# A change to a kernel

A Trainium2 kernel in raw Bass. Each change is traced through the code before it is run; then its result is given, and at the end why.

## The inputs

From the reference program:

~~~python
kernel_name = 'mk_gps_d1_gnn_r32_c95ee0'
~~~

The reference program's inputs, by name, type and shape:

~~~text
x: float32 [625, 256]
src: int32 [20000]
dst: int32 [20000]
L0_gnn_Wq: float32 [256, 256]
L0_gnn_bq: float32 [256]
L0_gnn_Wk: float32 [256, 256]
L0_gnn_bk: float32 [256]
L0_gnn_Wv: float32 [256, 256]
L0_gnn_bv: float32 [256]
L0_gnn_Wskip: float32 [256, 256]
L0_gnn_bskip: float32 [256]
L0_gnn_gamma: float32 [256]
L0_gnn_beta_ln: float32 [256]
L0_mix_w_qkv: float32 [1536, 256]
L0_mix_w_out: float32 [256, 512]
L0_mix_b_out: float32 [256]
L0_ffn_ln1_w: float32 [256]
L0_ffn_ln2_w: float32 [256]
L0_ffn_wq: float32 [256, 256]
L0_ffn_wk: float32 [128, 256]
L0_ffn_wv: float32 [128, 256]
L0_ffn_wo: float32 [256, 256]
L0_ffn_router_w: float32 [8, 256]
L0_ffn_w1: float32 [8, 682, 256]
L0_ffn_w2: float32 [8, 256, 682]
L0_ffn_w3: float32 [8, 682, 256]
~~~

## The kernel

This version passes the check below. Parts that the changes do not touch are left out, as marked.

~~~python
import numpy as np
import concourse.bass as bass
from concourse import mybir
from contextlib import ExitStack
fp32 = mybir.dt.float32
bf16 = mybir.dt.bfloat16
fp16 = mybir.dt.float16
i32 = mybir.dt.int32
u32 = mybir.dt.uint32
ALU = mybir.AluOpType
ACT = mybir.ActivationFunctionType
AX = mybir.AxisListType
N, D = 625, 256
NT, TP = 5, 125
KC = D // 128
# ... lines 16 to 23 stand in the diff
HH = HID // 2
# ... lines 25 to 28 left out
EPS = 1e-5
EPS_RMS = 1e-6
BIG = 1e30
def build(nc, x, edge_groups, edge_src, edge_dst, w_gnn, b_gnn_qk, b_gnn_vs, w_mix_kv, w_mix_q,
# ... lines 33 to 37 left out
    with ctx:
        def sb(name, shape, dt=fp32):
            return ctx.enter_context(nc.sbuf_tensor(name, shape, dt))
        def sem(name):
            return ctx.enter_context(nc.semaphore(name))
        W13 = sb("W13", [128, NE, KC, 2 * HID])
        W2 = sb("W2", [128, NE, 2 * HC, D])
        w2_flat = W2[:, :, :, :].rearrange("p e k d -> p (e k d)")
        kvc = w2_flat[:, 0:5120].rearrange("p (i n) -> p i n", i=NT)
        wgnn = w2_flat[:, 5120:7168].rearrange("p (k n) -> p k n", k=KC)
        wkv = w2_flat[:, 7168:9216].rearrange("p (k n) -> p k n", k=KC)
        wmq = w2_flat[:, 9216:10240].rearrange("p (e n) -> p e n", e=4)
        wmo = w2_flat[:, 10240:11264].rearrange("p (e n) -> p e n", e=4)
        M1 = w2_flat[:, 11264:12288].rearrange("p (e n) -> p e n", e=4)
        NLATE = 5
        late_flat = W13[:, NE - NLATE:NE, :, :].rearrange("p e k n -> p (e k n)")
        VS = late_flat[0:TP, 0:2560].rearrange("p (i n) -> p i n", i=NT)
        gqkT = late_flat[:, 2560:5060].rearrange("p (m n) -> p m n", m=4)
# ... lines 56 to 62 stand in the diff
        zrow = late_flat[:, 12565:12821]
        rowv = late_flat[0:TP, 12821:13589].rearrange("p (k n) -> p k n", k=3)
        gamma, beta, bout = (rowv[:, k, :] for k in range(3))
        CM = sb("CM", [128, 4352])
        AT = CM[0:TP, 0:1250].rearrange("p (u j n) -> p u j n", u=2, j=NT)
# ... lines 68 to 71 left out
        zero16 = CM[:, 3926:4182].bitcast(fp16)
        xblk = CM[:, 0:512].rearrange("p (u n) -> p u n", u=2)
        xTb = CM[:, 512:1024].rearrange("p (u k n) -> p u k n", u=2, k=KC)
        gb = CM[:, 1024:1024 + 4 * HH].rearrange("p (u j n) -> p u j n", u=2, j=2)
# ... lines 76 to 93 stand in the diff
        dsti = ER[0:TP, 1120:1280].bitcast(i32)
        srci = ER[0:TP, 1280:1440].bitcast(i32)
        iota16 = ER[0:TP, 1440:1756].bitcast(fp16)[:, 0:N]
        xnT = sb("xnT", [128, KC, N])
        xn = sb("xn", [TP, NT, D])
        x1 = sb("x1", [TP, NT, D])
        hrow = sb("hrow", [TP, NT, D])
# ... lines 101 to 107 left out
        ident = cf[:, 0:128]
# ... lines 109 to 114 left out
        causal = cbf[0:TP, 384:384 + TP]
# ... lines 116 to 123 stand in the diff
        rkv = sb("rkv", [TP, NT, 8])
        gmm = sb("gmm", [NG, 2])
        crow = sb("crow", [1, 512])
        rr = sb("rr", [1, 920])
# ... lines 128 to 130 left out
        rd = sb("rd", [TP, 4])
        mn2 = sb("mn2", [TP, 20])
        den2 = sb("den2", [TP, 20])
        rt = sb("rt", [TP, 864])
        rti = sb("rti", [TP, 64], u32)
        blki = sb("blki", [1, 32], i32)
        ps = ctx.enter_context(nc.psum_tensor("ps", [128, 8, 512], fp32))
        def flat(b, n=1024):
            return ps[:, b:b + (n + 511) // 512, :].rearrange("p b n -> p (b n)")[:, 0:n]
        ld_x, ld_const, ld_edges, ld_gnn, ld_mix, ld_ffn, ld_rows = (
            sem(n) for n in ("ld_x", "ld_const", "ld_edges", "ld_gnn", "ld_mix", "ld_ffn", "ld_rows"))
        ld_w, ld_late, xg_zeroed = sem("ld_w"), sem("ld_late"), sem("xg_zeroed")
        link_dve, link_pool = sem("link_dve"), sem("link_pool")
# ... lines 144 to 164 stand in the diff
        qkv_used = sem("qkv_used")
        S2_ps, max2_done, exp2_done, ET_ps, ET_done, AV2_done, y_done, O2_used = (
            sem(n) for n in ("S2_ps", "max2_done", "exp2_done", "ET_ps", "ET_done", "AV2_done",
                             "y_done", "O2_used"))
        yT_ps, yT_done, wo_ps, x2_done = (sem(n) for n in ("yT_ps", "yT_done", "wo_ps", "x2_done"))
        ms3, r3, flat_done, flatT_ps, flatT_done, logit_ps = (
            sem(n) for n in ("ms3", "r3", "flat_done", "flatT_ps", "flatT_done", "logit_ps"))
        rmax_done, rexp_done, sel_done, rank_ps, blk_done, slot_done, scattered = (
            sem(n) for n in ("rmax_done", "rexp_done", "sel_done", "rank_ps", "blk_done", "slot_done",
                             "scattered"))
        xblk_ld = [sem("xblk_ld0"), sem("xblk_ld1")]
        y_stored, last_y_stored, y_free = sem("y_stored"), sem("last_y_stored"), sem("y_free")
        mxT_ps, mxT_done, ab_ps, silu_done, g_done, gT_ps, gT_copied, y_ps, y_copied = (
            sem(n) for n in ("mxT_ps", "mxT_done", "ab_ps", "silu_done", "g_done", "gT_ps",
# ... lines 179 to 184 stand in the diff
            sp.dma_start(X, x.rearrange("(i p) c -> p i c", p=TP)).then_inc(ld_x, 16)
            sp.dma_start(cf[:, :], c_f32).then_inc(ld_const, 16)
            sp.dma_start(edgesg, edge_groups).then_inc(ld_edges, 16)
            sp.dma_start(crow[:, :], c_row).then_inc(ld_edges, 16)
            sp.dma_start(dsti, edge_dst).then_inc(ld_edges, 16)
            sp.dma_start(srci, edge_src).then_inc(ld_edges, 16)
            sp.dma_start(iota16, c_iota.partition_broadcast(TP)).then_inc(ld_edges, 16)
# ... lines 192 to 194 left out
            sp.dma_start(wkv, w_mix_kv).then_inc(ld_mix, 16)
            sp.dma_start(wmq, w_mix_q).then_inc(ld_mix, 16)
            sp.dma_start(wmo, w_mix_out).then_inc(ld_mix, 16)
# ... lines 198 to 201 left out
            sp.dma_start(wqkv, w_ffn_qkv).then_inc(ld_ffn, 16)
# ... lines 203 to 215 stand in the diff
                    sp.dma_start(W2[:, e, HC * j:HC * j + 2, :],
# ... lines 217 to 220 left out
            sp.wait_ge(var2, 1)
# ... lines 222 to 237 left out
        def _(pool):
            steps = [0]
            def link(ins):
                steps[0] += 1
                ins.then_inc(link_pool, 1)
                pool.wait_ge(link_pool, steps[0])
            nc.gpsimd.memset(powm[:, :], -0.5).then_inc(consts_set, 1)
            nc.gpsimd.memset(zero16, 0.0).then_inc(consts_set, 1)
            nc.gpsimd.memset(zrow, 0.0).then_inc(consts_set, 1)
# ... lines 247 to 271 stand in the diff
                for i in range(NT):
                    nc.gpsimd.indirect_dma_start(
                        xg, bass.IndirectOffsetOnAxis(rti[:, 40 + 5 * k + i:41 + 5 * k + i], 0),
                        hrow[:, i, :], None).then_inc(scattered, 16)
# ... lines 276 to 292 left out
        def _(act):
            for i in range(NT):
                act.wait_ge(xnT_ps, i + 1)
                nc.scalar.copy(xnT[:, :, i * TP:(i + 1) * TP],
                               ps[:, i % 2, 0:256].rearrange("p (k n) -> p k n", k=KC)[:, :, 0:TP]).then_inc(xnT_done, 1)
            act.wait_ge(bq_scaled, 1)
            for j in range(8):
                m, (a, b) = j // 2, HALVES[j % 2]
# ... lines 301 to 324 stand in the diff
                    act.wait_ge(AV_done, n - 1)
                nc.scalar.copy(AT[:, n % 2, :, :],
                               flat(4)[0:TP, 0:640].rearrange("p (j n) -> p j n", j=NT)[:, :, 0:TP]).then_inc(AT_done, 1)
            for n in range(20):
                act.wait_ge(S_used, n + 1)
                nc.scalar.activation(E[:, n % 3, :], E[:, n % 3, :], ACT.Exp,
# ... lines 331 to 336 stand in the diff
            nc.scalar.activation(VS[:, :, D:512], VS[:, :, D:512], ACT.Gelu).then_inc(gelu_done, 1)
# ... lines 338 to 366 left out
            for n in range(20):
# ... lines 368 to 372 left out
                nc.scalar.activation(E[:, n % 3, 0:w], flat(2 * (n % 2))[0:TP, 0:w], ACT.Exp,
                                     bias=mn2[:, n:n + 1], scale=1.0,
                                     accum_out=den2[:, n:n + 1]).then_inc(exp2_done, 1)
# ... lines 376 to 416 left out
        def _(pe):
# ... lines 418 to 423 left out
            for i in range(NT):
                pe.wait_ge(xn_done, i + 1)
# ... lines 426 to 431 stand in the diff
                m, (a, b) = j // 2, HALVES[j % 2]
                if j >= 4:
                    pe.wait_ge(qk_done, j - 3)
                for k in range(KC):
# ... lines 436 to 512 stand in the diff
                pe.wait_ge(A_done, n + 1)
# ... lines 514 to 519 left out
            for n in range(20):
# ... lines 521 to 524 left out
                for a, b in ((0, 512), (512, N)):
                    ins = nc.tensor.matmul(flat(2 * (n % 2))[0:TP, a:b], gqkT[r:r + 64, h // 2, i * TP:(i + 1) * TP],
                                           gqkT[r:r + 64, 2 + h // 2, a:b], start=True, stop=True)
# ... lines 528 to 539 stand in the diff
            gnn_AV(17)
            gnn_T(19)
            gnn_AV(18)
# ... lines 543 to 548 stand in the diff
                    pe.wait_ge(hT_done, i - 1)
                two_transposes(i % 2, hrow[:, i, :]).then_inc(hT_ps, 1)
# ... lines 551 to 603 left out
            for n in range(20):
# ... lines 605 to 612 left out
                for a, b in zip(edges, edges[1:]):
                    b1 = min(b, 512)
                    last = b == w
# ... lines 616 to 721 left out
        def _(dve):
            steps = [0]
            def link(ins):
                steps[0] += 1
                ins.then_inc(link_dve, 1)
                dve.wait_ge(link_dve, steps[0])
            def stats(src):
                for i in range(NT):
                    ins = nc.vector.bn_stats(st[:, i, :], src[:, i, :])
                link(ins)
# ... lines 732 to 738 stand in the diff
            nc.vector.tensor_reduce(gmm[:, 0:1], edgesg, AX.X, ALU.min)
            nc.vector.tensor_reduce(gmm[:, 1:2], edgesg, AX.X, ALU.max).then_inc(gmm_done, 1)
            dve.wait_ge(rstd1, 1)
            for i in range(NT):
                nc.vector.tensor_scalar(xn[:, i, :], X[:, i, :], mv[:, i, 0:1], rstd[:, i:i + 1],
                                        ALU.subtract, ALU.mult).then_inc(xn_done, 1)
            nc.vector.tensor_copy(srcf, srci)
            link(nc.vector.tensor_copy(dstf, dsti))
# ... lines 747 to 768 stand in the diff
            link(nc.vector.tensor_reduce(rr[:, 705:710], r3_, AX.X, ALU.max))
            link(nc.vector.tensor_scalar(rr[:, 710:715], rr[:, 700:705], -1.0, float(NG), ALU.mult, ALU.add))
            link(nc.vector.tensor_scalar(rr[:, 710:715], rr[:, 710:715], float(NG - 1), None, ALU.min))
            link(nc.vector.tensor_scalar(rr[:, 715:720], rr[:, 710:715], 1.0, None, ALU.add))
            link(nc.vector.tensor_tensor(rr[:, 715:720], rr[:, 715:720], rr[:, 705:710], ALU.max))
# ... lines 774 to 822 stand in the diff
                                               scalar=0.0, op0=ALU.mult, op1=ALU.add,
                                               accum_out=den[:, n:n + 1]).then_inc(A_done, 1)
            def gnn_out(i):
                dve.wait_ge(A_done, 4 * i + 4)
# ... lines 827 to 839 stand in the diff
                if n >= 3:
                    dve.wait_ge(AT_ps, n - 2)
                nc.vector.tensor_tensor_reduce(out=E[:, n % 3, :], in0=flat(2 * (n % 2))[0:TP, 0:N],
                                               in1=edge_mask[:, i, :], scale=1.0, scalar=3e38, op0=ALU.add, op1=ALU.min,
# ... lines 844 to 855 stand in the diff
                ins = nc.vector.scalar_tensor_tensor(out=hrow[:, i, :], in0=VS[:, i, D:512], scalar=mv[:, i, 0:1],
                                                     in1=gamma, op0=ALU.subtract, op1=ALU.mult)
            link(ins)
            for i in range(NT):
# ... lines 860 to 877 stand in the diff
                qk = ps[0:TP, 2 + i % 2, 0:384].rearrange("p (h s c) -> p h s c", h=6, s=2)
# ... lines 879 to 918 left out
            for i in range(NT):
# ... lines 920 to 926 stand in the diff
                                               op0=ALU.mult, op1=ALU.mult).then_inc(flat_done, 1)
# ... lines 928 to 1012 left out
def laid_out(a):
# ... lines 1014 to 1024 left out
    w13 = np.concatenate([a[f + "w1"], a[f + "w3"]], axis=1)
    ident = np.eye(128, dtype=np.float32)
# ... lines 1027 to 1040 left out
    cos, sin = np.cos(freqs), np.sin(freqs)
# ... lines 1042 to 1051 stand in the diff
        x_in=a["x"],
# ... lines 1053 to 1066 left out
        w13=w13.transpose(0, 2, 1).reshape(NE, KC, 128, 2 * HID).transpose(2, 0, 1, 3),
# ... lines 1068 to 1072 left out
        c_row=c_row,
# ... lines 1074 to 1084 left out
~~~

## The check

Each version is built for the chip and then run in the instruction-level simulator with its race detector on. The run must end, and the outputs must be finite and agree with the reference within bounds. A version can fail by a data race, a semaphore race, a deadlock, NaN or inf, wrong values, a read of memory that it has not written, or a refusal by the build. The simulator fills memory that was never written with NaN and refuses most reads of bytes that still belong to an earlier tile.

## Change 1, to the kernel above

~~~diff
--- before.py
+++ after.py
@@ -16,8 +16,9 @@
 H, C = 4, 64
 EDGES = 20000
 ET = EDGES // TP
-EG = 4
+EG = 5
 NG = ET // EG
+SLOTS = 4
 MH = 8
 MI = MH * C
 NE, HID = 8, 682
@@ -56,7 +57,7 @@
         edge_mask = late_flat[:, 5060:6624].bitcast(bf16)[0:TP, 0:3125].rearrange("p (i n) -> p i n", i=NT)
         X = late_flat[0:TP, 6624:7904].rearrange("p (i n) -> p i n", i=NT)
         cnt = late_flat[0:TP, 7904:11029].rearrange("p (i n) -> p i n", i=NT)
-        edgesg = late_flat[0:NG, 7904:8404].bitcast(i32)
+        edgesg = late_flat[0:NG, 7904:7904 + EG * TP].bitcast(i32)
         dbd = late_flat[:, 11029:11541].rearrange("p (e n) -> p e n", e=4)
         bvs = late_flat[0:TP, 11541:12053]
         M2 = late_flat[:, 12053:12565].rearrange("p (k n) -> p k n", k=KC)
@@ -76,18 +77,17 @@
         hTb = CM[:, 2390:2390 + 768].rearrange("p (j k n) -> p j k n", j=2, k=HC)
         yb = CM[:, 3158:3158 + 512].rearrange("p (u n) -> p u n", u=2)
         sl = CM[:, 3670:3670 + 2 * HH].rearrange("p (j n) -> p j n", j=2)
-        RING = sb("RING", [128, 3140])
-        ring16 = RING[:, 0:EG * 384].bitcast(fp16)
-        oh_src = ring16[0:TP, 0:EG * 640].rearrange("p (s n) -> p s n", s=EG)
-        oh_dst = ring16[0:TP, EG * 640:EG * 768].rearrange("p (s n) -> p s n", s=EG)
-        QKT = RING[:, 0:1875].rearrange("p (m n) -> p m n", m=3)
-        Vc = RING[0:TP, 1875:1875 + 640].rearrange("p (i n) -> p i n", i=NT)
-        qkr = RING[0:TP, 2515:2515 + 384]
-        Y1 = RING[0:TP, 0:1280].rearrange("p (i n) -> p i n", i=NT)
-        Y2 = RING[0:TP, 1280:2560].rearrange("p (i n) -> p i n", i=NT)
+        NEARLY = 3
+        ring = W13[:, 0:NEARLY, :, :].rearrange("p e k n -> p (e k n)")[0:TP, 0:SLOTS * EG * 384].bitcast(fp16)
+        ring = ring.rearrange("p (s k n) -> p s k n", s=SLOTS, k=EG)
+        QKV_MEM = sb("QKV_MEM", [128, 3140])
+        QKT = QKV_MEM[:, 0:1875].rearrange("p (m n) -> p m n", m=3)
+        Vc = QKV_MEM[0:TP, 1875:1875 + 640].rearrange("p (i n) -> p i n", i=NT)
+        qkr = QKV_MEM[0:TP, 2515:2515 + 384]
+        Y1 = QKV_MEM[0:TP, 0:1280].rearrange("p (i n) -> p i n", i=NT)
+        Y2 = QKV_MEM[0:TP, 1280:2560].rearrange("p (i n) -> p i n", i=NT)
         ER = sb("ER", [128, 1888])
         E = ER[0:TP, 0:1875].rearrange("p (s n) -> p s n", s=3)
-        sq = ER[0:TP, 0:1024]
         dstf = ER[0:TP, 0:160]
         srcf = ER[0:TP, 160:320]
         dstrel = ER[0:TP, 320:1120].rearrange("p (b t) -> p b t", b=NT)
@@ -116,8 +116,8 @@
         powm = sb("powm", [TP, 80])
         st = sb("st", [TP, NT, 6])
         mv = sb("mv", [TP, NT, 2])
-        v_eps = sb("v_eps", [TP, NT])
-        rstd = sb("rstd", [TP, NT])
+        v_eps = sb("v_eps", [TP, 2 * NT])
+        rstd = sb("rstd", [TP, 2 * NT])
         wmean = sb("wmean", [128, 32])
         ss = sb("ss", [TP, NT, 16])
         ssp = sb("ssp", [TP, NT, 8])
@@ -144,21 +144,20 @@
         consts_set = sem("consts_set")
         var1, rstd1, xn_done, xnT_ps, xnT_done = (
             sem(n) for n in ("var1", "rstd1", "xn_done", "xnT_ps", "xnT_done"))
-        bq_scaled, qk_ps, qk_done, vs_ps, vs_done = (
-            sem(n) for n in ("bq_scaled", "qk_ps", "qk_done", "vs_ps", "vs_done"))
+        bq_scaled, qk_ps, qk_done, vs_ps, vs_copied, vs_done = (
+            sem(n) for n in ("bq_scaled", "qk_ps", "qk_done", "vs_ps", "vs_copied", "vs_done"))
         gmm_done, gmm_ps, range_done = sem("gmm_done"), sem("gmm_ps"), sem("range_done")
         oh_built, oh_used, cnt_ps, cnt_done, mask_done = (
             sem(n) for n in ("oh_built", "oh_used", "cnt_ps", "cnt_done", "mask_done"))
-        wkv_centred, kv_ps, kv_copied, sq_done, sq_used, ssp_done, rkv_done, kv_normed = (
-            sem(n) for n in ("wkv_centred", "kv_ps", "kv_copied", "sq_done", "sq_used", "ssp_done",
-                             "rkv_done", "kv_normed"))
+        wmean_done, wkv_centred, kv_ps, kv_copied, sq_done, kv_normed, mix_ps, mix_used = (
+            sem(n) for n in ("wmean_done", "wkv_centred", "kv_ps", "kv_copied", "sq_done", "kv_normed", "mix_ps",
+                             "mix_used"))
         dots_ps, dbd_done, M1_ps, M1_done, M2_ps, M2_done = (
             sem(n) for n in ("dots_ps", "dbd_done", "M1_ps", "M1_done", "M2_ps", "M2_done"))
         xb_done, S_ps, S_used, exp_done, A_done, AT_ps, AT_done, AV_done, O_used, gelu_done = (
             sem(n) for n in ("xb_done", "S_ps", "S_used", "exp_done", "A_done", "AT_ps", "AT_done",
                              "AV_done", "O_used", "gelu_done"))
-        agg_done, varg, rstdg, var2, r2, ms2, hr = (
-            sem(n) for n in ("agg_done", "varg", "rstdg", "var2", "r2", "ms2", "hr"))
+        agg_done, varg, rstdg, var2, r2 = (sem(n) for n in ("agg_done", "varg", "rstdg", "var2", "r2"))
         h_done, hT_ps, hT_done, qkv_ps, qkr_done, vc_done, qkT_ps, qkT_done, qkr_used = (
             sem(n) for n in ("h_done", "hT_ps", "hT_done", "qkv_ps", "qkr_done", "vc_done", "qkT_ps",
                              "qkT_done", "qkr_used"))
@@ -179,6 +178,7 @@
                              "gT_copied", "y_ps", "y_copied"))
         y_gathered, out_done, out_stored = sem("y_gathered"), sem("out_done"), sem("out_stored")
         block = ctx.enter_context(nc.Block())
+        MIX_OUT = (9, 11, 13, 15, 17)
         HALVES = ((0, 313), (313, 625))
         @block.sync
         def _(sp):
@@ -203,13 +203,16 @@
             sp.dma_start(wo[:, :, :], w_ffn_o).then_inc(ld_ffn, 16)
             sp.dma_start(wr[:, :, :], w_router).then_inc(ld_ffn, 16)
             sp.dma_start(ln1c[:, :], ln1_col).then_inc(ld_ffn, 16)
-            for e in range(NE - NLATE):
+            for e in range(NEARLY, NE - NLATE):
                 sp.dma_start(W13[:, e, :, :], w13[:, e, :, :]).then_inc(ld_w, 16)
             sp.wait_ge(consts_set, 3)
             sp.dma_start(xg.rearrange("(p j) c -> p j c", p=128),
                          zrow.unsqueeze(1).to_broadcast([128, NB, D])).then_inc(xg_zeroed, 16)
             sp.dma_start(yg.rearrange("(p j) c -> p j c", p=128),
                          zrow.unsqueeze(1).to_broadcast([128, MAXB, D])).then_inc(xg_zeroed, 16)
+            sp.wait_ge(cnt_ps, NT)
+            for e in range(NEARLY):
+                sp.dma_start(W13[:, e, :, :], w13[:, e, :, :]).then_inc(ld_w, 16)
             sp.wait_ge(M2_done, 1)
             for e in range(NE):
                 for j in range(2):
@@ -247,25 +250,36 @@
             nc.gpsimd.memset(dbd, 0.0).then_inc(consts_set, 1)
             pool.wait_ge(consts_set, 4)
             pool.wait_ge(var1, 1)
-            nc.gpsimd.tensor_tensor(rstd[:, :], v_eps[:, :], powm[:, 0:NT], ALU.pow).then_inc(rstd1, 1)
+            nc.gpsimd.tensor_tensor(rstd[:, 0:NT], v_eps[:, 0:NT], powm[:, 0:NT], ALU.pow).then_inc(rstd1, 1)
             pool.wait_ge(ld_gnn, 48)
             nc.gpsimd.tensor_scalar(bqk[:, 0:2], bqk[:, 0:2], -1.0 / 8.0, 0.0, ALU.mult, ALU.add).then_inc(bq_scaled, 1)
+            pool.wait_ge(wmean_done, 1)
+            wk3 = wkv.rearrange("p k (h c) -> p (k h) c", c=C)
+            nc.gpsimd.tensor_tensor(wk3, wk3, wmean[:, :].unsqueeze(2).to_broadcast([128, 32, C]),
+                                    ALU.subtract).then_inc(wkv_centred, 1)
+            for i in range(NT):
+                pool.wait_ge(vs_copied, i + 1)
+                nc.gpsimd.tensor_tensor(VS[:, i, :], VS[:, i, :], bvs, ALU.add).then_inc(vs_done, 1)
             pool.wait_ge(ld_rows, 32)
             pool.wait_ge(ld_x, 16)
             link(nc.gpsimd.tensor_tensor(beta, beta, bout, ALU.add))
             for i in range(NT):
                 nc.gpsimd.tensor_tensor(x1[:, i, :], X[:, i, :], beta, ALU.add).then_inc(xb_done, 1)
-            pool.wait_ge(ssp_done, 1)
-            nc.gpsimd.tensor_tensor(rkv[:, :, :].rearrange("p i h -> p (i h)"),
-                                    ssp[:, :, :].rearrange("p i h -> p (i h)"), powm[:, 0:40], ALU.pow).then_inc(rkv_done, 1)
+            pool.wait_ge(sq_done, NT)
+            link(nc.gpsimd.tensor_scalar(ss[:, :, :], ss[:, :, :], 1.0 / C, EPS, ALU.mult, ALU.add))
+            link(nc.gpsimd.tensor_tensor(ssp[:, :, :], ss[:, :, 0:8], ss[:, :, 8:16], ALU.mult))
+            link(nc.gpsimd.tensor_tensor(rkv[:, :, :].rearrange("p i h -> p (i h)"),
+                                         ssp[:, :, :].rearrange("p i h -> p (i h)"), powm[:, 0:40], ALU.pow))
+            for i in range(NT):
+                kk = kvc[0:TP, i, 0:512].rearrange("p (h c) -> p h c", c=C)
+                nc.gpsimd.tensor_tensor(kk, kk, rkv[:, i, :].unsqueeze(2).to_broadcast([TP, MH, C]),
+                                        ALU.mult).then_inc(kv_normed, 1)
             pool.wait_ge(varg, 1)
-            nc.gpsimd.tensor_tensor(rstd[:, :], v_eps[:, :], powm[:, 0:NT], ALU.pow).then_inc(rstdg, 1)
+            nc.gpsimd.tensor_tensor(rstd[:, 0:NT], v_eps[:, 0:NT], powm[:, 0:NT], ALU.pow).then_inc(rstdg, 1)
             pool.wait_ge(var2, 1)
-            nc.gpsimd.tensor_tensor(rstd[:, :], v_eps[:, :], powm[:, 0:NT], ALU.pow).then_inc(r2, 1)
-            pool.wait_ge(ms2, 1)
-            nc.gpsimd.tensor_tensor(rt[:, 0:NT], rt[:, 5:10], powm[:, 0:NT], ALU.pow).then_inc(hr, 1)
+            nc.gpsimd.tensor_tensor(rstd[:, :], v_eps[:, :], powm[:, 0:2 * NT], ALU.pow).then_inc(r2, 1)
             pool.wait_ge(ms3, 1)
-            nc.gpsimd.tensor_tensor(rstd[:, :], v_eps[:, :], powm[:, 0:NT], ALU.pow).then_inc(r3, 1)
+            nc.gpsimd.tensor_tensor(rstd[:, 0:NT], v_eps[:, 0:NT], powm[:, 0:NT], ALU.pow).then_inc(r3, 1)
             pool.wait_ge(slot_done, 1)
             pool.wait_ge(xg_zeroed, 32)
             for k in range(2):
@@ -301,24 +315,34 @@
                 act.wait_ge(qk_ps, j + 1)
                 nc.scalar.activation(gqkT[:, m, a:b], ps[:, 2 + j % 4, 0:b - a], ACT.Identity,
                                      bias=bqk[:, m:m + 1], scale=-0.125 if m < 2 else 1.0).then_inc(qk_done, 1)
-            for b in range(NT):
+            def cnt_copy(b):
                 act.wait_ge(cnt_ps, b + 1)
                 if b == 0:
                     act.wait_ge(range_done, 1)
-                nc.scalar.copy(cnt[:, b, 0:512], ps[0:TP, b, :]).then_inc(cnt_done, 1)
-            nc.scalar.copy(cnt[:, 0:4, 512:N], ps[0:TP, 5, 0:4 * 113].rearrange("p (b n) -> p b n", b=4)).then_inc(cnt_done, 1)
-            nc.scalar.copy(cnt[:, 4, 512:N], ps[0:TP, 6, 0:113]).then_inc(cnt_done, 1)
-            for i in range(NT):
-                kv = flat(2 * (i % 2))[0:TP, :]
+                nc.scalar.copy(cnt[:, b, 0:512], ps[0:TP, 0, :]).then_inc(cnt_done, 1)
+                nc.scalar.copy(cnt[:, b, 512:N], ps[0:TP, 1, 0:N - 512]).then_inc(cnt_done, 1)
+            def kv_copy(i):
+                kv = flat(2 + 2 * (i % 2))[0:TP, :]
                 act.wait_ge(kv_ps, i + 1)
                 nc.scalar.copy(kvc[0:TP, i, :], kv).then_inc(kv_copied, 1)
-                if i:
-                    act.wait_ge(sq_used, i)
-                nc.scalar.activation(sq, kv, ACT.Square).then_inc(sq_done, 1)
-            act.wait_ge(M1_ps, 1)
-            nc.scalar.copy(M1, flat(5).rearrange("p (e n) -> p e n", e=4)).then_inc(M1_done, 1)
-            act.wait_ge(M2_ps, 1)
-            nc.scalar.copy(M2[:, :, :].rearrange("p k n -> p (k n)"), ps[:, 7, :]).then_inc(M2_done, 1)
+                act.wait_ge(kv_copied, i + 1)
+                for g in range(2 * MH):
+                    ins = nc.scalar.activation(kv[:, C * g:C * (g + 1)], kv[:, C * g:C * (g + 1)], ACT.Square,
+                                               accum_out=ss[:, i, g:g + 1])
+                ins.then_inc(sq_done, 1)
+            cnt_copy(0)
+            for i in range(NT):
+                act.wait_ge(vs_ps, i + 1)
+                nc.scalar.copy(VS[:, i, :], ps[0:TP, 6 + i % 2, :]).then_inc(vs_copied, 1)
+            cnt_copy(1)
+            kv_copy(0)
+            kv_copy(1)
+            cnt_copy(2)
+            kv_copy(2)
+            kv_copy(3)
+            cnt_copy(3)
+            kv_copy(4)
+            cnt_copy(4)
             def gnn_AT(n):
                 act.wait_ge(AT_ps, n + 1)
                 if n >= 2:
@@ -331,6 +355,13 @@
                                      bias=mn[:, n:n + 1], scale=-1.0).then_inc(exp_done, 1)
                 if n >= 2:
                     gnn_AT(n - 2)
+                if n in (4, 5):
+                    act.wait_ge(M1_ps, n - 3)
+                    nc.scalar.copy(M1[:, 2 * (n - 4):2 * (n - 3), :],
+                                   ps[:, 7, :].rearrange("p (e n) -> p e n", e=2)).then_inc(M1_done, 1)
+                if n == 7:
+                    act.wait_ge(M2_ps, 1)
+                    nc.scalar.copy(M2.rearrange("p k n -> p (k n)"), ps[:, 7, :]).then_inc(M2_done, 1)
             gnn_AT(18)
             gnn_AT(19)
             act.wait_ge(agg_done, NT)
@@ -426,6 +457,11 @@
                 if i >= 2:
                     pe.wait_ge(xnT_done, i - 1)
                 two_transposes(i % 2, xn[:, i, :]).then_inc(xnT_ps, 1)
+            pe.wait_ge(gmm_done, 1)
+            for k in range(2):
+                ins = nc.tensor.matmul(ps[0:1, 7, NG * k:NG * (k + 1)], gmm[:, k:k + 1], ident[0:NG, 0:NG],
+                                       start=True, stop=True)
+            ins.then_inc(gmm_ps, 1)
             pe.wait_ge(ld_gnn, 48)
             pe.wait_ge(xnT_done, NT)
             for j in range(8):
@@ -436,77 +472,105 @@
                     ins = nc.tensor.matmul(ps[:, 2 + j % 4, 0:b - a], wgnn[:, k, 128 * m:128 * (m + 1)],
                                            xnT[:, k, a:b], start=(k == 0), stop=(k == KC - 1))
                 ins.then_inc(qk_ps, 1)
-            for i in range(NT):
+            seq = pe.alloc_register("pe_tiles")
+            slot = pe.alloc_register("pe_slot")
+            pe.reg_mov(seq, 0)
+            pe.reg_mov(slot, 0)
+            big, small = ps[:, 0, :], ps[:, 1, 0:N - 512]
+            def zeros(start):
+                nc.tensor.matmul(big, zero16[:, 0:128], zero16, start=start, stop=not start)
+                return nc.tensor.matmul(small, zero16[:, 0:128], zero16[:, 0:N - 512], start=start, stop=not start)
+            def count(b):
+                first = pe.value_load(rangei[0:1, 0, b:b + 1], min_val=0, max_val=NG - 1)
+                last = pe.value_load(rangei[0:1, 1, b:b + 1], min_val=1, max_val=NG)
+                if b:
+                    pe.wait_ge(cnt_done, 2 * b)
+                zeros(True)
+                with pe.Fori(first, last):
+                    done = pe.snap(seq, min_val=0, max_val=NT * ET)
+                    r = ring[:, bass.ds(pe.snap(slot, min_val=0, max_val=SLOTS - 1), 1), :, :].rearrange("p a k n -> p (a k) n")
+                    for k in range(EG):
+                        pe.wait_ge(oh_built, done + (k + 1))
+                        nc.tensor.matmul(big, r[:, k, 640:768], r[:, k, 0:512], start=False, stop=False)
+                        nc.tensor.matmul(small, r[:, k, 640:768], r[:, k, 512:N], start=False,
+                                         stop=False).then_inc(oh_used, 1)
+                    pe.reg_add(seq, seq, EG)
+                    pe.reg_add(slot, slot, 1)
+                    pe.reg_mod(slot, slot, SLOTS)
+                zeros(False).then_inc(cnt_ps, 1)
+            def mix_kv(i):
                 if i >= 2:
-                    pe.wait_ge(vs_done, i - 1)
+                    pe.wait_ge(sq_done, i - 1)
+                for j in range(2):
+                    for k in range(KC):
+                        ins = nc.tensor.matmul(ps[0:TP, 2 + 2 * (i % 2) + j, :], xnT[:, k, i * TP:(i + 1) * TP],
+                                               wkv[:, k, 512 * j:512 * (j + 1)], start=(k == 0), stop=(k == KC - 1))
+                ins.then_inc(kv_ps, 1)
+            pe.wait_ge(range_done, 1)
+            pe.wait_ge(consts_set, 4)
+            count(0)
+            for i in range(NT):
+                if i >= 2:
+                    pe.wait_ge(vs_copied, i - 1)
                 for k in range(KC):
                     ins = nc.tensor.matmul(ps[0:TP, 6 + i % 2, :], xnT[:, k, i * TP:(i + 1) * TP],
                                            wgnn[:, k, 512:1024], start=(k == 0), stop=(k == KC - 1))
                 ins.then_inc(vs_ps, 1)
-            pe.wait_ge(gmm_done, 1)
-            for k in range(2):
-                ins = nc.tensor.matmul(ps[0:1, 0, 40 * k:40 * k + 40], gmm[:, k:k + 1], ident[0:NG, 0:NG],
-                                       start=True, stop=True)
-            ins.then_inc(gmm_ps, 1)
-            pe.wait_ge(range_done, 1)
-            pe.wait_ge(qk_done, 8)
-            pe.wait_ge(vs_done, NT)
-            pe.wait_ge(consts_set, 4)
-            seq = pe.alloc_register("pe_tiles")
-            pe.reg_mov(seq, 0)
-            for b in range(NT):
-                big = ps[:, b, :]
-                small = ps[:, 5, b * 113:b * 113 + 113] if b < 4 else ps[:, 6, 0:113]
-                def zeros(start):
-                    nc.tensor.matmul(big, zero16[:, 0:128], zero16, start=start, stop=not start)
-                    return nc.tensor.matmul(small, zero16[:, 0:128], zero16[:, 0:113], start=start, stop=not start)
-                first = pe.value_load(rangei[0:1, 0, b:b + 1], min_val=0, max_val=NG - 1)
-                last = pe.value_load(rangei[0:1, 1, b:b + 1], min_val=1, max_val=NG)
-                zeros(True)
-                with pe.Fori(first, last):
-                    done = pe.snap(seq, min_val=0, max_val=NT * ET)
-                    for k in range(EG):
-                        pe.wait_ge(oh_built, done + (k + 1))
-                        nc.tensor.matmul(big, oh_dst[:, k, :], oh_src[:, k, 0:512], start=False, stop=False)
-                        nc.tensor.matmul(small, oh_dst[:, k, :], oh_src[:, k, 512:N], start=False,
-                                         stop=False).then_inc(oh_used, 1)
-                    pe.reg_add(seq, seq, EG)
-                zeros(False).then_inc(cnt_ps, 1)
+            count(1)
             pe.wait_ge(ld_mix, 48)
             pe.wait_ge(wkv_centred, 1)
-            pe.wait_ge(cnt_done, NT + 2)
-            for i in range(NT):
-                if i >= 2:
-                    pe.wait_ge(sq_done, i - 1)
-                for j in range(2):
-                    for k in range(KC):
-                        ins = nc.tensor.matmul(ps[0:TP, 2 * (i % 2) + j, :], xnT[:, k, i * TP:(i + 1) * TP],
-                                               wkv[:, k, 512 * j:512 * (j + 1)], start=(k == 0), stop=(k == KC - 1))
-                ins.then_inc(kv_ps, 1)
-            pe.wait_ge(kv_normed, NT)
-            for p in range(4):
-                for i in range(NT):
-                    ins = nc.tensor.matmul(ps[:, 4, 128 * p:128 * (p + 1)],
-                                           kvc[0:TP, i, 512 + 128 * p:512 + 128 * (p + 1)],
-                                           kvc[0:TP, i, 128 * p:128 * (p + 1)], start=(i == 0), stop=(i == NT - 1))
-            ins.then_inc(dots_ps, 1)
-            pe.wait_ge(dbd_done, 1)
-            for p in range(4):
-                ins = nc.tensor.matmul(ps[:, 5 + p // 2, 256 * (p % 2):256 * (p % 2) + 256], dbd[:, p, :],
-                                       wmo[:, p, :], start=True, stop=True)
-            ins.then_inc(M1_ps, 1)
-            pe.wait_ge(M1_done, 1)
-            for m in range(KC):
+            pe.wait_ge(qk_done, 8)
+            mix_kv(0)
+            mix_kv(1)
+            count(2)
+            mix_kv(2)
+            mix_kv(3)
+            count(3)
+            mix_kv(4)
+            count(4)
+            pe.wait_ge(cnt_done, 2 * NT)
+            pe.wait_ge(sq_done, NT)
+            pe.wait_ge(vs_done, NT)
+            def mix_dots():
+                pe.wait_ge(kv_normed, NT)
                 for p in range(4):
-                    ins = nc.tensor.matmul(ps[:, 7, 256 * m:256 * (m + 1)], wmq[:, p, 128 * m:128 * (m + 1)],
-                                           M1[:, p, :], start=(p == 0), stop=(p == 3))
-            ins.then_inc(M2_ps, 1)
-            pe.wait_ge(M2_done, 1)
+                    for i in range(NT):
+                        ins = nc.tensor.matmul(ps[:, 7, 128 * p:128 * (p + 1)],
+                                               kvc[0:TP, i, 512 + 128 * p:512 + 128 * (p + 1)],
+                                               kvc[0:TP, i, 128 * p:128 * (p + 1)], start=(i == 0), stop=(i == NT - 1))
+                ins.then_inc(dots_ps, 1)
+            def mix_M1(half):
+                if half:
+                    pe.wait_ge(M1_done, 1)
+                else:
+                    pe.wait_ge(dbd_done, 1)
+                for p in (2 * half, 2 * half + 1):
+                    ins = nc.tensor.matmul(ps[:, 7, 256 * (p % 2):256 * (p % 2) + 256], dbd[:, p, :],
+                                           wmo[:, p, :], start=True, stop=True)
+                ins.then_inc(M1_ps, 1)
+            def mix_M2():
+                pe.wait_ge(M1_done, 2)
+                for m in range(KC):
+                    for p in range(4):
+                        ins = nc.tensor.matmul(ps[:, 7, 256 * m:256 * (m + 1)], wmq[:, p, 128 * m:128 * (m + 1)],
+                                               M1[:, p, :], start=(p == 0), stop=(p == 3))
+                ins.then_inc(M2_ps, 1)
+            def mix_out(i):
+                if i:
+                    pe.wait_ge(mix_used, i)
+                else:
+                    pe.wait_ge(M2_done, 1)
+                for k in range(KC):
+                    ins = nc.tensor.matmul(ps[0:TP, 7, 0:256], xnT[:, k, i * TP:(i + 1) * TP], M2[:, k, :],
+                                           start=(k == 0), stop=(k == KC - 1))
+                ins.then_inc(mix_ps, 1)
             def gnn_AV(n):
                 i, h = n // 4, n % 4
                 pe.wait_ge(AT_done, n + 1)
+                if h == 0 and i:
+                    pe.wait_ge(O_used, i)
                 for j in range(NT):
-                    ins = nc.tensor.matmul(ps[0:TP, 6 + i % 2, C * h:C * (h + 1)], AT[:, n % 2, j, :],
+                    ins = nc.tensor.matmul(ps[0:TP, 6, C * h:C * (h + 1)], AT[:, n % 2, j, :],
                                            VS[:, j, C * h:C * (h + 1)], start=(j == 0), stop=(j == NT - 1))
                 ins.then_inc(AV_done, 1)
             def gnn_T(n):
@@ -528,12 +592,14 @@
                 ins.then_inc(S_ps, 1)
                 if n >= 2:
                     gnn_T(n - 2)
-                if h == 0:
-                    if i >= 2:
-                        pe.wait_ge(O_used, i - 1)
-                    for k in range(KC):
-                        nc.tensor.matmul(ps[0:TP, 6 + i % 2, 256:512], xnT[:, k, i * TP:(i + 1) * TP], M2[:, k, :],
-                                         start=(k == 0), stop=(k == KC - 1))
+                if n == 2:
+                    mix_dots()
+                if n in (4, 5):
+                    mix_M1(n - 4)
+                if n == 7:
+                    mix_M2()
+                if n in MIX_OUT:
+                    mix_out(MIX_OUT.index(n))
                 if n >= 3:
                     gnn_AV(n - 3)
             gnn_T(18)
@@ -543,6 +609,7 @@
             gnn_AV(19)
             pe.wait_ge(ld_ffn, 64)
             pe.wait_ge(S_used, 20)
+            pe.wait_ge(mix_used, NT)
             for i in range(NT):
                 pe.wait_ge(h_done, i + 1)
                 if i >= 2:
@@ -732,7 +799,7 @@
                 for i in range(NT):
                     ins = nc.vector.bn_aggr(mv[:, i, :], st[:, i, :])
                 link(ins)
-                return nc.vector.tensor_scalar(v_eps[:, :], mv[:, :, 1], EPS, None, ALU.add)
+                return nc.vector.tensor_scalar(v_eps[:, 0:NT], mv[:, :, 1], EPS, None, ALU.add)
             dve.wait_ge(ld_x, 16)
             stats(X).then_inc(var1, 1)
             dve.wait_ge(ld_edges, 80)
@@ -747,22 +814,23 @@
             for b in range(NT):
                 ins = nc.vector.tensor_scalar(dstrel[:, b, :], dstf, float(TP * b), None, ALU.subtract)
             link(ins)
-            for i in range(NT):
-                dve.wait_ge(vs_ps, i + 1)
-                nc.vector.tensor_tensor(VS[:, i, :], ps[0:TP, 6 + i % 2, :], bvs, ALU.add).then_inc(vs_done, 1)
+            dve.wait_ge(ld_mix, 48)
+            link(nc.vector.tensor_reduce(wmean[:, :], wkv.rearrange("p k (h c) -> p (k h) c", c=C), AX.X, ALU.add))
+            nc.vector.tensor_scalar(wmean[:, :], wmean[:, :], 1.0 / C, None, ALU.mult).then_inc(wmean_done, 1)
             dve.wait_ge(gmm_ps, 1)
-            g = rr[:, 0:80].rearrange("p (k g) -> p k g", k=2)
-            link(nc.vector.tensor_copy(rr[:, 0:80], ps[0:1, 0, 0:80]))
-            r1 = rr[:, 80:280].rearrange("p (b g) -> p b g", b=NT)
-            r2_ = rr[:, 280:480].rearrange("p (b g) -> p b g", b=NT)
-            lo = crow[:, 0:200].rearrange("p (b g) -> p b g", b=NT)
-            hi = crow[:, 200:400].rearrange("p (b g) -> p b g", b=NT)
-            up = crow[:, 400:440].unsqueeze(1).to_broadcast([1, NT, NG])
-            down_ = crow[:, 440:480].unsqueeze(1).to_broadcast([1, NT, NG])
+            g = rr[:, 0:2 * NG].rearrange("p (k g) -> p k g", k=2)
+            link(nc.vector.tensor_copy(rr[:, 0:2 * NG], ps[0:1, 7, 0:2 * NG]))
+            bg = NT * NG
+            r1 = rr[:, 80:80 + bg].rearrange("p (b g) -> p b g", b=NT)
+            r2_ = rr[:, 280:280 + bg].rearrange("p (b g) -> p b g", b=NT)
+            lo = crow[:, 0:bg].rearrange("p (b g) -> p b g", b=NT)
+            hi = crow[:, 200:200 + bg].rearrange("p (b g) -> p b g", b=NT)
+            up = crow[:, 400:400 + NG].unsqueeze(1).to_broadcast([1, NT, NG])
+            down_ = crow[:, 440:440 + NG].unsqueeze(1).to_broadcast([1, NT, NG])
             nc.vector.tensor_tensor(r1, hi, g[:, 0:1, :].to_broadcast([1, NT, NG]), ALU.is_ge)
             link(nc.vector.tensor_tensor(r2_, lo, g[:, 1:2, :].to_broadcast([1, NT, NG]), ALU.is_le))
             link(nc.vector.tensor_tensor(r1, r1, r2_, ALU.mult))
-            r3_ = rr[:, 480:680].rearrange("p (b g) -> p b g", b=NT)
+            r3_ = rr[:, 480:480 + bg].rearrange("p (b g) -> p b g", b=NT)
             nc.vector.tensor_tensor(r2_, r1, down_, ALU.mult)
             link(nc.vector.tensor_tensor(r3_, r1, up, ALU.mult))
             nc.vector.tensor_reduce(rr[:, 700:705], r2_, AX.X, ALU.max)
@@ -774,49 +842,41 @@
             nc.vector.tensor_copy(rangei[:, :, :].rearrange("p k b -> p (k b)"), rr[:, 710:720]).then_inc(range_done, 1)
             dve.wait_ge(range_done, 1)
             seq = dve.alloc_register("dve_tiles")
+            slot = dve.alloc_register("dve_slot")
             dve.reg_mov(seq, 0)
-            dve.sem_inc(oh_used, EG)
+            dve.reg_mov(slot, 0)
+            dve.sem_inc(oh_used, SLOTS * EG)
             for b in range(NT):
                 first = dve.value_load(rangei[0:1, 0, b:b + 1], min_val=0, max_val=NG - 1)
                 last = dve.value_load(rangei[0:1, 1, b:b + 1], min_val=1, max_val=NG)
                 with dve.Fori(first, last) as gi:
                     done = dve.snap(seq, min_val=0, max_val=NT * ET)
+                    r = ring[:, bass.ds(dve.snap(slot, min_val=0, max_val=SLOTS - 1), 1), :, :].rearrange("p a k n -> p (a k) n")
                     for k in range(EG):
                         dve.wait_ge(oh_used, done + (k + 1))
-                        nc.vector.tensor_scalar(oh_src[:, k, 0:N], iota16, srcf[:, bass.ds(EG * gi + k, 1)], None,
+                        nc.vector.tensor_scalar(r[:, k, 0:N], iota16, srcf[:, bass.ds(EG * gi + k, 1)], None,
                                                 ALU.is_equal)
-                        nc.vector.tensor_scalar(oh_dst[:, k, :], iota16[:, 0:128],
+                        nc.vector.tensor_scalar(r[:, k, 640:768], iota16[:, 0:128],
                                                 dstrel[:, b, bass.ds(EG * gi + k, 1)], None,
                                                 ALU.is_equal).then_inc(oh_built, 1)
                     dve.reg_add(seq, seq, EG)
-            dve.wait_ge(ld_mix, 48)
-            link(nc.vector.tensor_reduce(wmean[:, :], wkv.rearrange("p k (h c) -> p (k h) c", c=C), AX.X, ALU.add))
-            link(nc.vector.tensor_scalar(wmean[:, :], wmean[:, :], 1.0 / C, None, ALU.mult))
-            wk3 = wkv.rearrange("p k (h c) -> p (k h) c", c=C)
-            nc.vector.tensor_tensor(wk3, wk3, wmean[:, :].unsqueeze(2).to_broadcast([128, 32, C]),
-                                    ALU.subtract).then_inc(wkv_centred, 1)
-            dve.wait_ge(cnt_done, NT + 2)
+                    dve.reg_add(slot, slot, 1)
+                    dve.reg_mod(slot, slot, SLOTS)
+            dve.wait_ge(cnt_done, 2 * NT)
             for i in range(NT):
                 nc.vector.tensor_scalar(edge_mask[:, i, :], cnt[:, i, :], 0.0, BIG, ALU.is_equal, ALU.mult)
-            for i in range(NT):
-                dve.wait_ge(sq_done, i + 1)
-                nc.vector.tensor_reduce(ss[:, i, :], sq.rearrange("p (h c) -> p h c", c=C), AX.X, ALU.add).then_inc(sq_used, 1)
-            dve.wait_ge(sq_used, NT)
-            link(nc.vector.tensor_scalar(ss[:, :, :], ss[:, :, :], 1.0 / C, EPS, ALU.mult, ALU.add))
-            nc.vector.tensor_tensor(ssp[:, :, :], ss[:, :, 0:8], ss[:, :, 8:16], ALU.mult).then_inc(ssp_done, 1)
-            dve.wait_ge(rkv_done, 1)
-            dve.wait_ge(kv_copied, NT)
-            for i in range(NT):
-                kk = kvc[0:TP, i, 0:512].rearrange("p (h c) -> p h c", c=C)
-                nc.vector.tensor_tensor(kk, kk, rkv[:, i, :].unsqueeze(2).to_broadcast([TP, MH, C]),
-                                        ALU.mult).then_inc(kv_normed, 1)
-            dve.wait_ge(dots_ps, 1)
-            dve.wait_ge(consts_set, 4)
-            for r in (0, 64):
-                ins = nc.vector.tensor_scalar(dbd[r:r + 64, :, r:r + 64],
-                                              ps[r:r + 64, 4, :].rearrange("p (e n) -> p e n", e=4)[:, :, r:r + 64],
-                                              1.0 / N, None, ALU.mult)
-            ins.then_inc(dbd_done, 1)
+            def mix_dbd():
+                dve.wait_ge(dots_ps, 1)
+                dve.wait_ge(consts_set, 4)
+                for r in (0, 64):
+                    ins = nc.vector.tensor_scalar(dbd[r:r + 64, :, r:r + 64],
+                                                  ps[r:r + 64, 7, :].rearrange("p (e n) -> p e n", e=4)[:, :, r:r + 64],
+                                                  1.0 / N, None, ALU.mult)
+                ins.then_inc(dbd_done, 1)
+            def mix_add(i):
+                dve.wait_ge(mix_ps, i + 1)
+                dve.wait_ge(xb_done, i + 1)
+                nc.vector.tensor_tensor(x1[:, i, :], ps[0:TP, 7, 0:256], x1[:, i, :], ALU.add).then_inc(mix_used, 1)
             def gnn_weigh(n):
                 dve.wait_ge(exp_done, n + 1)
                 nc.vector.tensor_tensor_reduce(out=E[:, n % 3, :], in0=E[:, n % 3, :], in1=cnt[:, n // 4, :], scale=1.0,
@@ -827,13 +887,11 @@
                 link(nc.vector.tensor_scalar(rd[:, :], den[:, 4 * i:4 * i + 4], 1e-16, None, ALU.add))
                 link(nc.vector.reciprocal(rd[:, :], rd[:, :]))
                 dve.wait_ge(AV_done, 4 * i + 4)
-                o = ps[0:TP, 6 + i % 2, :]
-                link(nc.vector.tensor_tensor(hrow[:, i, :].rearrange("p (h c) -> p h c", c=C),
-                                             o[:, 0:256].rearrange("p (h c) -> p h c", c=C),
-                                             rd[:, :].unsqueeze(2).to_broadcast([TP, H, C]), ALU.mult))
+                nc.vector.tensor_tensor(hrow[:, i, :].rearrange("p (h c) -> p h c", c=C),
+                                        ps[0:TP, 6, 0:256].rearrange("p (h c) -> p h c", c=C),
+                                        rd[:, :].unsqueeze(2).to_broadcast([TP, H, C]), ALU.mult).then_inc(O_used, 1)
+                dve.wait_ge(O_used, i + 1)
                 nc.vector.tensor_tensor(VS[:, i, D:512], VS[:, i, D:512], hrow[:, i, :], ALU.add).then_inc(agg_done, 1)
-                dve.wait_ge(xb_done, NT)
-                nc.vector.tensor_tensor(x1[:, i, :], o[:, 256:512], x1[:, i, :], ALU.add).then_inc(O_used, 1)
             for n in range(20):
                 i = n // 4
                 dve.wait_ge(S_ps, n + 1)
@@ -844,12 +902,16 @@
                                                accum_out=mn[:, n:n + 1]).then_inc(S_used, 1)
                 if n:
                     gnn_weigh(n - 1)
-                if n % 4 == 3 and n > 4:
+                if n == 3:
+                    mix_dbd()
+                if n in MIX_OUT:
+                    mix_add(MIX_OUT.index(n))
+                if n % 4 == 2 and n > 4:
                     gnn_out(i - 1)
             gnn_weigh(19)
             gnn_out(NT - 1)
             dve.wait_ge(gelu_done, 1)
-            dve.wait_ge(O_used, NT)
+            dve.wait_ge(mix_used, NT)
             stats(VS[:, :, D:512]).then_inc(varg, 1)
             dve.wait_ge(rstdg, 1)
             for i in range(NT):
@@ -860,18 +922,15 @@
                 ins = nc.vector.scalar_tensor_tensor(out=x1[:, i, :], in0=hrow[:, i, :], scalar=rstd[:, i:i + 1],
                                                      in1=x1[:, i, :], op0=ALU.mult, op1=ALU.add)
             link(ins)
-            stats(x1).then_inc(var2, 1)
+            stats(x1)
+            nc.vector.tensor_scalar(v_eps[:, NT:2 * NT], mv[:, :, 1], 1.0 + EPS_RMS, EPS * EPS_RMS, ALU.mult,
+                                    ALU.add).then_inc(var2, 1)
             dve.wait_ge(r2, 1)
-            link(nc.vector.tensor_tensor(rt[:, 10:15], rstd[:, :], rstd[:, :], ALU.mult))
-            link(nc.vector.tensor_tensor(rt[:, 15:20], rt[:, 10:15], mv[:, :, 1], ALU.mult))
-            nc.vector.tensor_scalar(rt[:, 5:10], rt[:, 15:20], EPS_RMS, None, ALU.add).then_inc(ms2, 1)
+            for i in range(NT):
+                nc.vector.tensor_scalar(hrow[:, i, :], x1[:, i, :], mv[:, i, 0:1], rstd[:, NT + i:NT + i + 1],
+                                        ALU.subtract, ALU.mult).then_inc(h_done, 1)
             for i in range(NT):
                 nc.vector.tensor_scalar(xn[:, i, :], x1[:, i, :], mv[:, i, 0:1], rstd[:, i:i + 1], ALU.subtract, ALU.mult)
-            dve.wait_ge(hr, 1)
-            link(nc.vector.tensor_tensor(rt[:, 20:25], rt[:, 0:5], rstd[:, :], ALU.mult))
-            for i in range(NT):
-                nc.vector.tensor_scalar(hrow[:, i, :], x1[:, i, :], mv[:, i, 0:1], rt[:, 20 + i:21 + i],
-                                        ALU.subtract, ALU.mult).then_inc(h_done, 1)
             rot = rt[:, 64:64 + 768].rearrange("p (k n) -> p k n", k=2)
             for i in range(NT):
                 dve.wait_ge(qkv_ps, i + 1)
@@ -920,7 +979,7 @@
                 ins = nc.vector.tensor_tensor_reduce(out=hrow[:, i, :], in0=xn[:, i, :], in1=xn[:, i, :], scale=1.0 / D,
                                                      scalar=0.0, op0=ALU.mult, op1=ALU.add, accum_out=rt[:, 30 + i:31 + i])
             link(ins)
-            nc.vector.tensor_scalar(v_eps[:, :], rt[:, 30:35], EPS_RMS, None, ALU.add).then_inc(ms3, 1)
+            nc.vector.tensor_scalar(v_eps[:, 0:NT], rt[:, 30:35], EPS_RMS, None, ALU.add).then_inc(ms3, 1)
             dve.wait_ge(r3, 1)
             for i in range(NT):
                 nc.vector.scalar_tensor_tensor(out=hrow[:, i, :], in0=xn[:, i, :], scalar=rstd[:, i:i + 1], in1=ln2,
@@ -1042,10 +1101,10 @@
     c_rope = np.stack([np.concatenate([cos, cos], 1), np.concatenate([-sin, sin], 1)])
     c_row = np.zeros((1, 512), np.float32)
     b = np.arange(NT)
-    c_row[0, 0:200] = np.repeat(TP * b, NG)
-    c_row[0, 200:400] = np.repeat(TP * b + TP - 1, NG)
-    c_row[0, 400:440] = np.arange(NG) + 1
-    c_row[0, 440:480] = NG - np.arange(NG)
+    c_row[0, 0:NT * NG] = np.repeat(TP * b, NG)
+    c_row[0, 200:200 + NT * NG] = np.repeat(TP * b + TP - 1, NG)
+    c_row[0, 400:400 + NG] = np.arange(NG) + 1
+    c_row[0, 440:440 + NG] = NG - np.arange(NG)
     c_row[0, 480:480 + NB] = np.arange(NB)
     c_row[0, 500:508] = 2 * np.arange(8) + 1
     return dict(
~~~

### Trace

1. Hunks in order.
- EG 4→5, NG 40→32, new SLOTS=4; `edgesg` becomes [32, 625].
- One-hot ring moves from RING into W13 experts 0–2; RING becomes QKV_MEM; `sq` goes.
- `v_eps`, `rstd` widen to 10 columns.
- Semaphores: vs_copied, wmean_done, mix_ps, mix_used added; sq_used, ssp_done, rkv_done, ms2, hr removed.
- SP loads W13 experts 0–2 after cnt_ps.
- Pool takes wkv centring, the bvs add and kv normalisation.
- ACT copies counts from banks 0/1, VS from 6/7, kv from 2–5, squares with accum_out, and copies M1/M2 inside the S loop.
- PE: gmm earlier in bank 7, `count(b)` interleaved with VS and kv, mix steps in bank 7, AV in bank 6.
- DVE: wmean early, ring slots, mix_dbd/mix_add, gnn_out one trip earlier, fused RMS factor.
- Host: c_row offsets use NG.

2. Sizes. ET = 20000/125 = 160, NG = 160/5 = 32. The ring needs 4·5·384 = 7680 words; three experts give 3·2·1364 = 8184. Late data starts at expert 3, so they do not overlap. Viewed as fp16 that is 15360 = 4·5·768, and columns 640:768 end exactly at 768. QKV_MEM keeps 3140 words; the named growth is 40 bytes.

3. Range arithmetic. bg = 160: r1 is 80:240, r2_ 280:440, r3_ 480:640, clear of 700:720. crow `lo` 0:160 and `hi` 200:360 match the host's `0:NT * NG` and `200:200 + NT * NG`. The host's `edge_groups` line is left out; its shape cannot be checked.

4. Can DVE overwrite a ring slot still being read? `dve.sem_inc(oh_used, SLOTS * EG)` gives 20. Tile t waits for t+1, so tile 0 needs 1; tile 20 needs 21, meaning PE has finished tile 0, whose slot 0 it reuses. Tile 37 needs 38, meaning 18 tiles used, so tile 17 is finished. Both engines advance `seq` by 5 and `slot` modulo 4, and neither resets between b. PE reads tile t after `oh_built` ≥ t+1, incremented on the second write of DVE's in-order queue. The ring holds.

5. Does the late W13 DMA hit the ring? `sp.wait_ge(cnt_ps, NT)`: the fifth increment sits on the closing zeros matmul, and matmuls complete in program order as the Trainium skill's TensorE page states. DVE's writes precede PE's reads through oh_built. `range(NEARLY, NE - NLATE)` is range(3, 3), empty, so experts 0–2 are loaded once, in the same order. xg zeroing stays before the wait.

6. Early banks. gmm writes bank 7 at columns 0:64; DVE copies them before range_done. PE waits range_done before VS i=1 takes bank 7. Count b=0 writes banks 0/1 after `xnT_done, NT`. For b=1 PE waits cnt_done 2, for b=4 it waits 8; ACT gives two per block. Bank 0's count group never shares its bank with another open group, so the start flag clears nothing of a neighbour.

7. VS: ACT copies banks 6/7, vs_copied; Pool adds bvs after its ld_gnn 48 wait; PE waits vs_done NT before using VS. VS i=2 waits vs_copied 1 before rewriting bank 6. PSUM is not touched by Pool: its operands, VS, bvs, wkv, kvc and ss among them, are all SBUF.

8. Interleaving, ACT against PE. PE: count0, VS, count1, kv0, kv1, count2, kv2, kv3, count3, kv4, count4. ACT: cnt0, VS, cnt1, kv0, kv1, cnt2, kv2, kv3, cnt3, kv4, cnt4. count2 needs cnt_done 4, reached by cnt1. kv2 needs sq_done 1, from ACT's kv0. kv3 needs 2; kv4 needs 3, from kv2, which ACT runs before cnt3. No wait points forward. wkv_centred comes from Pool after wmean_done, which DVE gives before the count loops. kv0/kv1 need banks 2–5 free: `qk_done, 8`.

9. In-place Square: is the copy's read of kv ordered before the overwrite? ACT waits `kv_copied, i + 1`. Sixteen 64-column pieces each stay in one bank, fp32, legal for ScalarE in PSUM. `ss[:, i, g]` gets all 16 columns. sq_done is on the last of a strict FIFO. Pool waits sq_done NT, then links the three small ops; the kvc multiply is also covered because each kv_copied wait preceded the squares.

10. Mix in the S loop. PE n=2 dots: kv_normed 5, bank 7. DVE n=3 dbd after weigh(2). PE n=4 first passes T(2), which needs A_done 3, given by that weigh(2), then waits dbd_done. ACT n=4 waits M1_ps 1, copies halves 0:2; PE n=5 waits M1_done 1; ACT n=5 waits M1_ps 2. PE n=7 needs M1_done 2, and ACT n=7 copies M2. mix_out(0) at n=9 waits M2_done; mix_out(1) at n=11 waits mix_used 1, given by DVE n=9; the last, n=17, waits 4 from DVE n=15. So bank 7 always has its reader finished before the next writer. SP's M2_done wait still covers the last reads of kvc, wmo, wmq and M1 in W2.

11. Bank 6, now single. gnn_out(0) runs at DVE n=6, waiting AV_done 4. PE AV(3) is at n=6 and needs AT_done 4; ACT's AT(3) at n=5 waits AT_ps 4, from PE n=5. PE n=6's T(4) needs A_done 5, from DVE n=5. Then PE n=7 AV(4) waits O_used 1. Middle: gnn_out(1) at n=10, AV(8) at n=11 waits 2. Last: gnn_out(3) at n=18 needs AV_done 16 from AV(15) at n=18; AV(16) at n=19 waits 4. gnn_out(4) is after PE's tail. No cycle.

12. x1: mix_add waits xb_done i+1 and takes one PSUM input. DVE waits `mix_used, NT` before the x1 update. PE waits the same before the FFN.

13. RMS: is the fused factor right? rstd·(var·rstd² + e)^-½ equals (var + e(var+EPS))^-½ = (var(1+e) + EPS·e)^-½, matching the two scalars 1.0 + EPS_RMS and EPS·EPS_RMS. The v_eps 0:5 write precedes var2's increment in DVE order; Pool reads 10 columns with powm 0:10. xn is now written after h_done; its printed reader is DVE much later. Later DVE increments (qkv_used, qkr_done) follow xn in order, and the attention chain comes back to DVE. PE's early xn transposes ended long before.

14. Overlaps: cnt block 0 covers edgesg (7904:8529); `range_done` is awaited before the copy. E reuses dstf/srcf only after DVE's own count loops, whose tiles PE has consumed by cnt_done. Dynamic slot operands on PE and DVE use `bass.ds` of a bounded snap; the Trainium skill does not say how many registers this needs, and nothing printed shows a shortage.

15. Weighing. No printed line yields a race, cycle, unwritten read or wrong index. The riskiest new access is the W13 DMA over the ring, closed by `sp.wait_ge(cnt_ps, NT)`; next is the shared bank 7, closed by mix_used and M1_done. Residual doubt sits in the dynamic operands and left-out host lines. The forecast is a pass.

Verdict before the run: it passes the check (chance of passing: 80 in 100).

### Result

The version failed with a data race.

~~~text
RaceCondition: Single-core race (core 0)
READ(W13) without proper synchronization with prior op WRITE(W13) which is DVE instruction #401, but this READ is only synchronized with DVE instructions through #400.
Prior Instruction I-3958 : DVE TensorScalarPtr wait:S[cnt_done]>=10 out=[dt.bfloat16@W13_set+26488:[[43648, 125], [1, 625]]] in=[dt.float32@W13_set+16088:[[21824, 125], [1, 625]], 0, 1000000000000000000000000000000] op0=AluOpType.is_equal reverse0=False op1=AluOpType.mult reverse1=False apply_transpose=False is_tensor_scalar_addr=False is_scalar_tensor_tensor=False is_tensor_tensor_scan=False negate_second_output=False 
Current Instruction I-3964 : DVE TENSOR_TENSOR_REDUCE_ADD_MIN wait:S[S_ps]>=1 out=[dt.float32@ER_set:[[1888, 125], [1, 625]], dt.float32@mn_set:[[20, 125], [1, 1]]] in=[dt.float32@ps_set:[[4096, 125], [1, 625]], dt.bfloat16@W13_set+26488:[[43648, 125], [1, 625]], 300000000000000000000000000000000000000, 1] isa_opcode=174 verify=True op_name=TENSOR_TENSOR_REDUCE_ADD_MIN rd1_en=True subdim=0 shape=CustomDveShape.TTSS imm2=0.0 row=1 perf_max=0 stateful=False 
~~~

## Trying a fix

Both instructions are DVE's. Prior I-3958, DVE #401, writes `edge_mask[:, 0, :]`: offset 26488 in bf16 is word 13244 = 3·2728 + 5060, and its input 16088 = 8184 + 7904 is `cnt` block 0. Current I-3964, the first `tensor_tensor_reduce` of the S loop, reads that mask after `S_ps` 1, which proves DVE only through #400. PE starts S after `cnt_done`, `sq_done` and `vs_done`; none depends on a mask. Change 1 removed the `sq_used` wait and the `link` that stood after the mask loop, so program order alone remained. The repair tried here makes DVE wait for a completion at or after the fifth mask. A `link` after the loop does this once for all five, since every later trip reads some mask. No other printed DVE sequence shows the same slip.

~~~diff
--- before.py
+++ after.py
@@ -865,5 +865,6 @@
             dve.wait_ge(cnt_done, 2 * NT)
             for i in range(NT):
-                nc.vector.tensor_scalar(edge_mask[:, i, :], cnt[:, i, :], 0.0, BIG, ALU.is_equal, ALU.mult)
+                ins = nc.vector.tensor_scalar(edge_mask[:, i, :], cnt[:, i, :], 0.0, BIG, ALU.is_equal, ALU.mult)
+            link(ins)
             def mix_dbd():
                 dve.wait_ge(dots_ps, 1)
~~~

The fifth mask now increments `link_dve`, and DVE waits for it before the first S reduction; completion in queue order covers the other four masks. `steps` supplies the next count, so later `link` calls still wait for the right counts, and the wait depends only on DVE itself, so no cycle arises. No memory is added. The remaining risk is a second fault further on, in the bank 7 steps, `gnn_out` or the fused RMS part, which the run had not reached; their printed waits look complete. Chance of passing: 85 in 100.

The patched version passed the check.

The pass confirms that the missing DVE wait was the fault and that no second one stood behind it in this check; the patched version was not run on a chip. The patch cures the race. An increment on each mask with a wait before each block's first read would also serve.

## Why change 1 failed

The deciding rule comes from the message: DVE program order does not order a read after a write; a waited increment or an explicit drain must cover the write. Before the change the reduces after the masks raised `sq_used`, and `dve.wait_ge(sq_used, NT)` and the `link` that followed covered the masks too, though neither was written for them.

On a chip the Trainium skill's VectorE page measures stale same-engine reads between consecutive operations and says one intervening DVE operation removes them. Four masks stand between this write and this read, so harm is unlikely; this program was not run on a chip.

The trace in hindsight. No step visited the mask write and its reader. Step 1 lists "sq_used, ssp_done, rkv_done, ms2, hr removed" but never asks what `dve.wait_ge(sq_used, NT)` had ordered besides the squares. Step 10 starts its walk of the S loop with the mix steps at n=2, and step 14 examines E and cnt but passes over `edge_mask`.

Step 15's "No printed line yields a race" is therefore false, and its doubt about dynamic operands pointed elsewhere: the patched version passed with those operands unchanged. The unstated assumption was that DVE order alone carries the mask to the next DVE instruction.

The printed code showed otherwise. The kernel uses `link` for DVE results that DVE reads back. After the change, the lines from the mask loop to n=0 hold only function definitions and the wait on `S_ps`, with no increment on any mask.

To carry over. When a change moves a block off an engine, list the waits that leave with it, whether on that engine's own increments or on increments that other engines raise after waiting for it. For each earlier write whose completion those waits proved, find what now covers its first read on the same engine.
